# Reworked DRAM staging of the split query and key rows (plain high/low planes, stacked at load), a score lead of eight groups, and new filler matmuls in the last turn

A Trainium2 kernel in raw Bass, reviewed for correctness before it was run.

## The reference

~~~python
import numpy as np
import jax
import jax.numpy as jnp
def _softmax(x, axis=-1):
    return jax.nn.softmax(x, axis=axis)
def _gelu(x):
    return jax.nn.gelu(x, approximate=True)
def _silu(x):
    return jax.nn.silu(x)
def _sigmoid(x):
    return jax.nn.sigmoid(x)
def _layernorm(x, axis=-1, eps=1e-05):
    m = jnp.mean(x, axis=axis, keepdims=True)
    v = jnp.var(x, axis=axis, keepdims=True)
    return (x - m) / jnp.sqrt(v + eps)
def _scatter_add(tgt, idx, src, axis=0):
    return tgt.at[idx].add(src)
def _segment_sum(src, seg, n):
    return jax.ops.segment_sum(src, seg, n)
kernel_name = 'mk_prb_d1_jaxref_r8_ab6775'
def setup_inputs(seed: int=0):
    np.random.seed(seed)
    _w = jnp.asarray
    def _L0_attn_setup():
        import jax, jax.numpy as jnp
        import numpy as np
        NUM_HEADS = 16
        PAD_ID = 0.0
        key = jax.random.key(seed)
        ks = jax.random.split(key, 9)
        B, T, C = (2, 256, 128)
        x = jax.random.normal(ks[0], (B, T, C), dtype=jnp.float32)
        lim = (6.0 / (C + C)) ** 0.5
        def w(k):
            return jax.random.uniform(k, (C, C), dtype=jnp.float32, minval=-lim, maxval=lim)
        def b(k):
            return jax.random.uniform(k, (C,), dtype=jnp.float32)
        return {'x': x, 'wq_w': w(ks[1]), 'wq_b': b(ks[2]), 'wk_w': w(ks[3]), 'wk_b': b(ks[4]), 'wv_w': w(ks[5]), 'wv_b': b(ks[6]), 'wo_w': w(ks[7]), 'wo_b': b(ks[8])}
    _L0_attn_in = _L0_attn_setup()
    def _L0_ffn_setup():
        import jax, jax.numpy as jnp
        import numpy as np
        N_EXP = 8
        TOP_K = 2
        CAPACITY_FACTOR = 1.25
        key = jax.random.key(seed)
        ks = jax.random.split(key, 5)
        B, T, D = (4, 128, 128)
        H = 4 * D
        E = N_EXP
        x = jax.random.normal(ks[0], (B, T, D), jnp.float32)
        gate_w = jax.random.normal(ks[1], (D, E), jnp.float32) * 0.02
        c_fc = jax.random.normal(ks[2], (E, D, H), jnp.float32) * 0.02
        fc_bias = jnp.zeros((E, 1, H), jnp.float32)
        c_proj = jax.random.normal(ks[3], (E, H, D), jnp.float32) * 0.02
        proj_bias = jnp.zeros((E, 1, D), jnp.float32)
        return dict(x=x, gate_w=gate_w, c_fc=c_fc, fc_bias=fc_bias, c_proj=c_proj, proj_bias=proj_bias)
    _L0_ffn_in = _L0_ffn_setup()
    _d = {'L0_attn_x': _L0_attn_in['x'], 'L0_attn_wq_w': _L0_attn_in['wq_w'], 'L0_attn_wq_b': _L0_attn_in['wq_b'], 'L0_attn_wk_w': _L0_attn_in['wk_w'], 'L0_attn_wk_b': _L0_attn_in['wk_b'], 'L0_attn_wv_w': _L0_attn_in['wv_w'], 'L0_attn_wv_b': _L0_attn_in['wv_b'], 'L0_attn_wo_w': _L0_attn_in['wo_w'], 'L0_attn_wo_b': _L0_attn_in['wo_b'], 'L0_ffn_gate_w': _L0_ffn_in['gate_w'], 'L0_ffn_c_fc': _L0_ffn_in['c_fc'], 'L0_ffn_fc_bias': _L0_ffn_in['fc_bias'], 'L0_ffn_c_proj': _L0_ffn_in['c_proj'], 'L0_ffn_proj_bias': _L0_ffn_in['proj_bias']}
    _x0 = _d['L0_attn_x']
    _d['L0_attn_x'] = jax.random.normal(jax.random.fold_in(jax.random.key(seed), 1), (8, 512, 128), dtype=_x0.dtype)
    del _x0
    return _d
def reference(L0_attn_x, L0_attn_wq_w, L0_attn_wq_b, L0_attn_wk_w, L0_attn_wk_b, L0_attn_wv_w, L0_attn_wv_b, L0_attn_wo_w, L0_attn_wo_b, L0_ffn_gate_w, L0_ffn_c_fc, L0_ffn_fc_bias, L0_ffn_c_proj, L0_ffn_proj_bias):
    def _L0_attn_ref(x, wq_w, wq_b, wk_w, wk_b, wv_w, wv_b, wo_w, wo_b):
        import jax, jax.numpy as jnp
        import numpy as np
        NUM_HEADS = 16
        PAD_ID = 0.0
        B, T, C = x.shape
        H = NUM_HEADS
        Dh = C // H
        scale = Dh ** (-0.5)
        q = (x @ wq_w.T + wq_b).reshape(B, T, H, Dh)
        k = (x @ wk_w.T + wk_b).reshape(B, T, H, Dh)
        v = (x @ wv_w.T + wv_b).reshape(B, T, H, Dh)
        scores = jnp.einsum('bthd,bshd->bhts', q, k) * scale
        key_mask = (x[:, :, 0] != PAD_ID)[:, None, None, :]
        scores = jnp.where(key_mask, scores, -jnp.inf)
        attn = jax.nn.softmax(scores, axis=-1)
        out = jnp.einsum('bhts,bshd->bthd', attn, v).reshape(B, T, C)
        return out @ wo_w.T + wo_b
    def _L0_ffn_ref(x, gate_w, c_fc, fc_bias, c_proj, proj_bias):
        import jax, jax.numpy as jnp
        import numpy as np
        N_EXP = 8
        TOP_K = 2
        CAPACITY_FACTOR = 1.25
        B, T, D = x.shape
        n = B * T
        E, k = (N_EXP, TOP_K)
        cap = int(CAPACITY_FACTOR * n * k / E)
        xt = x.reshape(n, D)
        logits = xt @ gate_w
        top_logits, top_idx = jax.lax.top_k(logits, k)
        masked = jnp.full_like(logits, -jnp.inf)
        masked = masked.at[jnp.arange(n)[:, None], top_idx].set(top_logits)
        router_probs = jax.nn.softmax(masked, axis=-1)
        exp_mask = jax.nn.one_hot(top_idx, E, dtype=jnp.int32)
        exp_mask = jnp.transpose(exp_mask, (1, 0, 2))
        exp_rank = jnp.cumsum(exp_mask.reshape(k * n, E), axis=0) - 1
        exp_rank = exp_rank.reshape(k, n, E)
        exp_mask = exp_mask * (exp_rank < cap).astype(jnp.int32)
        used_capacity = jnp.sum(exp_mask, axis=(0, 1))
        exp_rank = jnp.sum(exp_mask * exp_rank, axis=-1)
        exp_weights = exp_mask.astype(x.dtype) * router_probs[None]
        rank_oh = jax.nn.one_hot(exp_rank, cap, dtype=x.dtype)
        cb_weight = jnp.einsum('kne,knc->nec', exp_weights, rank_oh)
        sec_mask = (cb_weight != 0).astype(x.dtype)
        exp_batches = jnp.einsum('nec,nd->ecd', sec_mask, xt)
        h = jnp.einsum('ecd,edh->ech', exp_batches, c_fc) + fc_bias
        h = jax.nn.gelu(h, approximate=False)
        exp_out = jnp.einsum('ech,ehd->ecd', h, c_proj) + proj_bias
        out = jnp.einsum('nec,ecd->nd', cb_weight, exp_out)
        return out.reshape(B, T, D)
    x = L0_attn_x
    xn = _layernorm(x, axis=-1)
    x = x + _L0_attn_ref(xn, L0_attn_wq_w, L0_attn_wq_b, L0_attn_wk_w, L0_attn_wk_b, L0_attn_wv_w, L0_attn_wv_b, L0_attn_wo_w, L0_attn_wo_b) + _L0_ffn_ref(xn, L0_ffn_gate_w, L0_ffn_c_fc, L0_ffn_fc_bias, L0_ffn_c_proj, L0_ffn_proj_bias)
    return x
_drawn_inputs = setup_inputs
def setup_inputs(seed=0):
    import zlib
    import numpy as np
    out = dict(_drawn_inputs(seed))
    spreads = {'L0_ffn_fc_bias': (0.0, 0.625), 'L0_ffn_proj_bias': (0.0, 0.1)}
    factors = {'L0_attn_wk_b': 8.0}
    for name, (base, spread) in spreads.items():
        noise = np.random.default_rng([zlib.crc32(name.encode()), seed]).standard_normal(out[name].shape)
        drawn = base * np.exp(spread * noise) if base else spread * noise
        out[name] = jnp.asarray(drawn.astype(out[name].dtype))
    for name, factor in factors.items():
        out[name] = (out[name] * factor).astype(out[name].dtype)
    return out
~~~

## The kernel before

This version passed the check below.

Parts that the change does not touch are left out, as marked.

~~~python
from contextlib import ExitStack
import concourse.bass as bass
from concourse import mybir
from concourse.alu_op_type import AluOpType as ALU
F32 = mybir.dt.float32
F32R = mybir.dt.float32r
I32 = mybir.dt.int32
ACT = mybir.ActivationFunctionType
AX = mybir.AxisListType
P = 128
B, T, C = 8, 512, 128
H, DH = 16, 8
E, TOPK = 8, 2
HID = 4 * C
N = B * T
CAP = int(1.25 * N * TOPK / E)
SLOTS = E * CAP
NT = N // P
TT = T // P
HC = HID // P
ST = CAP // P
SCALE = float(DH) ** -0.5
EPS = 1e-5
MASKED = -float(2 ** 100)
UH = 8
UNITS = H // UH
GROUPS = 2 * TT
GB = UNITS * GROUPS
LEAD = 7
HALVES = 2 * UNITS
QUAD = 4
STRIP = P // QUAD
ROW_MASK = 3 * DH
ROW_MAX = ROW_MASK + 1
NR_MAX, NR_EXP = ROW_MASK + 1, ROW_MASK + 3
HI, LO = (1, 0), (0, 1)
BIGSLOT = 4.0 * SLOTS
CH = [(0, 512), (512, 512), (1024, 256)]
NCH = len(CH)
KN = TOPK * NT
EXPERTS_AFTER = 3
COMBINED_BY_POOL = 4
N_CONST, N_LATER = 8, 3
WR_DMAS, LOAD_DMAS, MAX_DMAS = 4, 8, 4
ZERO_DMAS = 10
D_FIRST = (LEAD + 4) * 2
D_TURN = GB * 2 + 3
D_EXPERTS_FROM = D_FIRST + EXPERTS_AFTER * D_TURN + D_TURN
GROUPS_BEFORE = (EXPERTS_AFTER + 1) * GB + 4
COMBINED_AT = {GROUPS_BEFORE + 13 + 7 * b: b for b in range(COMBINED_BY_POOL, B - 1)}
class Count:
    def __init__(self, since=0):
        self.count, self.since = 0, since
    def step(self, k=1):
        self.count += k
        self.since += k
    def value(self, k=0):
        return self.count + k
def x_filled(b, g):
    n = b * GB + g
    experts_before = E * HC * NCH if n >= GROUPS_BEFORE else 0
    attn_turned = (n - 2) // GB if n >= 2 else 0
    return 1 + 4 * (n + 1) + (n + 3) // 4 + attn_turned + experts_before
def maxima_taken(m):
    return x_filled(0, 4 * (m - 1)) + 1 if m else 1
BETWEEN = [("rows", 0), ("rows", 1), ("results", 0), ("rows", 2), ("results", 1), ("results", 2)]
D_EXPERT = len(BETWEEN)
def rows_item(e, c):
    return D_EXPERTS_FROM + (NCH + (e - 1) * D_EXPERT + BETWEEN.index(("rows", c)) if e else c)
def results_end(e):
    return D_EXPERTS_FROM + NCH + (e + 1) * D_EXPERT - (NCH if e == E - 1 else 0)
def build(nc, x, wq, wk, wv, gate, wo, bq, bk, bv, bo, c_fc, fcb, c_proj, pjb, ident_d, prefix_d, keys_d, tail_d, out):
    with ExitStack() as ctx:
        def sb(name, shape, dt=F32):
            return ctx.enter_context(nc.sbuf_tensor(name, shape, dt))
        def ps(name, shape=(P, 512)):
            return ctx.enter_context(nc.psum_tensor(name, list(shape), F32))
        def sem(name):
            return ctx.enter_context(nc.semaphore(name))
        q_rows = nc.dram_tensor("q_rows", [B, H, ROW_MASK, T], F32, kind="Internal").ap()
        k_rows = nc.dram_tensor("k_rows", [B, H, ROW_MAX, T], F32, kind="Internal").ap()
        slot_x = nc.dram_tensor("slot_x", [SLOTS, C], F32, kind="Internal").ap()
        slot_y = nc.dram_tensor("slot_y", [SLOTS, C], F32, kind="Internal").ap()
        ident = sb("ident", [P, P])
        prefix = sb("prefix", [P, P])
        prefix_r = sb("prefix_r", [P, P], F32R)
        ones_r = sb("ones_r", [P, P], F32R)
        ones = sb("ones", [P, P])
        keys = sb("keys", [P, 2 * E])
        wq_s, wk_s, wo_s = sb("wq_s", [C, C]), sb("wk_s", [C, C]), sb("wo_s", [C, C])
        wvg_s = sb("wvg_s", [C, C + E])
        bq_s, bk_s = sb("bq_s", [C, 1]), sb("bk_s", [C, 1])
        bv_s, bo_s = sb("bv_s", [P, C]), sb("bo_s", [P, C])
        acc = sb("acc", [P, NT, C])
        xn_all = sb("xn_all", [P, NT, C])
        v_all = sb("v_all", [P, NT, C])
        K = [sb(f"K{u}", [P, 2, T], F32R) for u in range(UNITS)]
        Q = [sb(f"Q{u}", [P, 2, T], F32R) for u in range(UNITS)]
        probs = sb("probs", [P, 8, T])
# ... lines 100 to 116 left out
        hid_f = hid[:, :, :].rearrange("p a b -> p (a b)")
        parts = {(w, q): hid_f[:, (2 * w + q) * 2 * T:(2 * w + q + 1) * 2 * T].rearrange("p (s t) -> p s t", s=2)
                 for w in range(2) for q in range(2)}
        xT = [ye[:, TT * q:TT * (q + 1), :].rearrange("p n c -> p (n c)") for q in range(2)]
# ... lines 121 to 128 left out
        rstd = [sb(f"rstd{q}", [P, TT]) for q in range(2)]
        mrow = [sb(f"mrow{q}", [1, T], F32R) for q in range(2)]
        logit = sb("logit", [P, NT, E])
        top = sb("top", [P, TOPK, NT])
# ... lines 133 to 202 left out
        def rows(t, b, k=0, n=TT):
            return t[:, bass.ds(b * TT + k, n), :]
        def wait(eng, s, value):
            if value > 0:
# ... lines 207 to 218 left out
        def _(sp):
            def load_x(b):
                sp.dma_start(rows(acc, b), rows(x_v, b)).then_inc(s_xin[b], 16)
            load_x(0)
            sp.dma_start(ident[:], ident_d).then_inc(s_ident, 16)
            load_x(1)
            for t, src in ((wq_s, wq), (bq_s, bq), (wk_s, wk), (bk_s, bk)):
                sp.dma_start(t[:], src).then_inc(s_const, 16)
            sp.dma_start(wvg_s[:, 0:C], wv).then_inc(s_const, 16)
            sp.dma_start(wvg_s[:, C:C + E], gate).then_inc(s_const, 16)
            sp.dma_start(bv_s[:], bv.to_broadcast([P, C])).then_inc(s_const, 16)
            sp.dma_start(bo_s[:], bo.to_broadcast([P, C])).then_inc(s_const, 16)
            for b in range(2, B):
                load_x(b)
            for t, src in ((prefix, prefix_d), (keys, keys_d), (wo_s, wo)):
                sp.dma_start(t[:], src).then_inc(s_later, 16)
            def write_stacks(b, q):
                sp.wait_ge(s_lo, b * 2 + 2)
                for w, stack in ((0, q_rows), (1, k_rows)):
                    three = stack[b, :, 0:ROW_MASK, :].rearrange("h (c r) t -> h c (r t)", r=3)
                    sp.dma_start(three[:, :, 0:2 * T], parts[w, q].rearrange("p s t -> p (s t)")).then_inc(s_wr[b], 16)
                    sp.dma_start(three[:, :, 2 * T:3 * T], parts[w, q][:, HI[w], :]).then_inc(s_wr[b], 16)
            def load_quad(b, u, q):
                h0 = u * UH + QUAD * q
                if u == 0 and q == 0:
                    sp.wait_ge(s_wr[b], WR_DMAS * 16)
                    sp.wait_ge(s_wm[b % 2], b // 2 * 16 + 16)
                for h in range(QUAD):
                    for tile, stack, n in ((Q[u], q_rows, ROW_MASK), (K[u], k_rows, ROW_MAX)):
                        sp.dma_start(tile[STRIP * h:STRIP * h + n, q, :].bitcast(F32), stack[b, h0 + h]
                                     ).then_inc(s_load[u][q], 16)
            def max_rows(u, q, m):
                sp.wait_ge(s_xd, maxima_taken(m))
                for h in range(QUAD):
                    at = STRIP * h + ROW_MAX
                    sp.dma_start(Q[u][at:at + 2, q, :].bitcast(F32), nmT[q][2 * h:2 * h + 2, :].bitcast(F32)
                                 ).then_inc(s_nq[q], 16)
            for b in range(3):
                write_stacks(b, b % 2)
            sp.wait_ge(s_ones, 2 * UNITS)
            load_quad(0, 0, 0)
            for b in range(3, 6):
                write_stacks(b, b % 2)
            load_quad(0, 0, 1)
            for b in range(6, B):
                write_stacks(b, b % 2)
                load_quad(0, 1, b % 2)
            for q in range(2):
                max_rows(0, q, q)
            def load_rows(e):
                sp.dma_start(xe[:], slot_x_v[e]).then_inc(s_xe, 16)
            def load_expert(e):
# ... lines 271 to 273 left out
                sp.dma_start(fcb_s[q][:], fcb[e]).then_inc(s_w[q], 16)
                sp.dma_start(pjb_s[q][:], pjb[e].to_broadcast([P, C])).then_inc(s_w[q], 16)
            def experts():
                for q in range(2):
# ... lines 278 to 326 left out
                put_out(b)
            sp.wait_ge(s_out, B * 16)
        @block.gpsimd
        def _(pool):
            for tile in (*Q, *K):
                nc.gpsimd.memset(tile[:].bitcast(F32), 1.0).then_inc(s_ones, 1)
            pool.wait_ge(s_const, N_CONST * 16)
            pool.wait_ge(s_later, N_LATER * 16)
            nc.gpsimd.memset(ones_r[:].bitcast(F32), 1.0)
            nc.gpsimd.tensor_copy(prefix_r[:], prefix[:]).then_inc(s_prefix, 1)
            def front(b, q):
                pool.wait_ge(s_xn, b + 1)
                pool.wait_ge(s_xT, b + 1)
                wait(pool, s_wm[q], b // 2 * 16)
                if b > 0:
                    add_bv(b - 1)
                nc.gpsimd.tensor_scalar(mrow[q][:], xT[q][0:1, :], 0.0, MASKED, ALU.is_equal, ALU.mult).then_inc(s_mask, 1)
                pool.wait_ge(s_mask, b + 1)
                pool.dma_start(k_rows[bass.ds(b, 1), :, ROW_MASK, :], mrow[q][:, None, :].bitcast(F32).to_broadcast([1, H, T])
                               ).then_inc(s_wm[q], 16)
            def add_bv(b):
                pool.wait_ge(s_ve, b * 2 + 2)
                nc.gpsimd.tensor_tensor(rows(v_all, b), rows(v_all, b), bv_s[:, None, :].to_broadcast([P, TT, C]), ALU.add)
            each_batch(front)
            add_bv(B - 1)
            for n in range(2):
                nc.gpsimd.memset(v_aug[n][:], 0.0).then_inc(s_fill, 1)
                pool.wait_ge(s_fill, 1 + 3 * n)
                for q in range(2):
                    va = v_aug[n][:].rearrange("p j (u r) c -> p (j u) r c", u=UNITS)
                    nc.gpsimd.memset(va[:, :, 4 * q:4 * q + 4, 16 + q], 1.0).then_inc(s_fill, 1)
            steps = [0]
            def link(ins):
                ins.then_inc(s_slots, 1)
                steps[0] += 1
                pool.wait_ge(s_slots, steps[0])
            pool.wait_ge(s_ranks, 1)
            pool.wait_ge(s_scan, 1)
            flat = [t.rearrange("p n e -> p (n e)") for t in (scan[:], total[:], rank[:], hot[:].bitcast(F32))]
            link(nc.gpsimd.tensor_tensor(flat[0], flat[0], flat[1], ALU.subtract))
            link(nc.gpsimd.tensor_tensor(flat[2], flat[0], flat[2], ALU.add))
            nc.gpsimd.tensor_tensor(scan[:], hot[:].bitcast(F32), keys[:, None, E:2 * E].to_broadcast([P, KN, E]), ALU.mult)
            link(nc.gpsimd.tensor_tensor(flat[2], flat[2], flat[3], ALU.mult))
            for half in (4, 2, 1):
                nc.gpsimd.tensor_tensor(rank[:, :, 0:half], rank[:, :, 0:half], rank[:, :, half:2 * half], ALU.add)
                link(nc.gpsimd.tensor_tensor(scan[:, :, 0:half], scan[:, :, 0:half], scan[:, :, half:2 * half], ALU.add))
            r_at, r_base = rank[:, :, 0], scan[:, :, 0]
            link(nc.gpsimd.tensor_scalar(keep[:], r_at, float(CAP), None, ALU.is_lt))
            link(nc.gpsimd.tensor_tensor(slot_f[:], r_at, keep[:], ALU.mult))
            link(nc.gpsimd.tensor_tensor(slot_f[:], slot_f[:], r_base, ALU.add))
            nc.gpsimd.tensor_copy(get_i[:], slot_f[:])
            link(nc.gpsimd.tensor_scalar(put_f[:], keep[:], -BIGSLOT, BIGSLOT, ALU.mult, ALU.add))
            link(nc.gpsimd.tensor_tensor(put_f[:], put_f[:], slot_f[:], ALU.add))
            pool.wait_ge(s_prob, 1)
            nc.gpsimd.tensor_tensor(wgt[:], prob[:], keep[:], ALU.mult)
            link(nc.gpsimd.tensor_copy(put_i[:], put_f[:]))
            for b in range(B):
                pool.wait_ge(s_wr[b], WR_DMAS * 16)
            per = SLOTS * C // P // ZERO_DMAS
            nc.gpsimd.memset(hid_f[:, 0:per], 0.0).then_inc(s_fill, 1)
            pool.wait_ge(s_fill, 7)
            for h in range(ZERO_DMAS):
                pool.dma_start(slot_x.rearrange("(p h r) c -> h p (r c)", p=P, h=ZERO_DMAS)[h], hid_f[:, 0:per]
                               ).then_inc(s_zero[h % 2], 16)
                wait(pool, s_zero[1 - h % 2], (h + 1) // 2 * 16)
            pool.wait_ge(s_xn, B)
            pool.wait_ge(s_zero[(ZERO_DMAS - 1) % 2], ZERO_DMAS // 2 * 16)
            for k in range(TOPK):
                for n in range(NT):
                    col = k * NT + n
                    wait(pool, s_put[col % 2], col // 2 * 16)
                    pool.indirect_dma_start(slot_x, bass.IndirectOffsetOnAxis(ap=put_i[:, col:col + 1], axis=0),
                                            xn_all[:, n, :], None, bounds_check=SLOTS - 1, oob_is_err=False
                                            ).then_inc(s_put[col % 2], 16)
                    if col < 2 * B and col % 2 == 1:
                        b = col // 2
                        nc.gpsimd.tensor_tensor(rows(acc, b), rows(acc, b), bo_s[:, None, :].to_broadcast([P, TT, C]),
                                                ALU.add).then_inc(s_bo, 1)
            for e in range(E):
                q = e % 2
                pool.wait_ge(s_w[q], e // 2 * 64 + 64)
                wide = "p (h c) -> p h c"
                nc.gpsimd.tensor_tensor(wfc_parts[q][0][:].rearrange(wide, c=P), wfc[q][:].rearrange(wide, c=P),
                                        ones[:, None, :].to_broadcast([P, HC, P]), ALU.mult).then_inc(s_split, 1)
                pool.wait_ge(s_split, e * 2 + 1)
                nc.gpsimd.tensor_tensor(wfc_parts[q][1][:], wfc[q][:], wfc_parts[q][0][:].bitcast(F32), ALU.subtract
                                        ).then_inc(s_split, 1)
            def combine(b):
                for q in range(2):
                    pool.wait_ge(s_get[b][q], TOPK * TT // 2 * 16)
                got = xn_all[:, b * TOPK * TT:(b + 1) * TOPK * TT, :].rearrange("p (k n) c -> p k n c", k=TOPK)
                weights = wgt[:].rearrange("p (k n) -> p k n", k=TOPK)[:, :, b * TT:(b + 1) * TT]
                for k in range(TOPK):
                    last = nc.gpsimd.tensor_tensor(got[:, k], got[:, k],
                                                   weights[:, k, :, None].to_broadcast([P, TT, C]), ALU.mult)
                link(last)
                link(nc.gpsimd.tensor_tensor(rows(acc, b), rows(acc, b), got[:, 0], ALU.add))
                nc.gpsimd.tensor_tensor(rows(acc, b), rows(acc, b), got[:, 1], ALU.add).then_inc(s_comb_p, 1)
            pool.wait_ge(s_slot, E * 16 + 16)
            for b in range(B):
                for k in range(TOPK):
                    for n in range(TT):
                        col = k * NT + b * TT + n
                        if k * TT + n >= 2:
                            pool.wait_ge(s_get[b][n % 2], (k * TT + n) // 2 * 16)
                        elif b > 0:
                            pool.wait_ge(s_get[b - 1][n % 2], TOPK * TT // 2 * 16)
                        pool.indirect_dma_start(gathered(b, k * TT + n), None, slot_y,
                                                bass.IndirectOffsetOnAxis(ap=get_i[:, col:col + 1], axis=0),
                                                bounds_check=SLOTS - 1, oob_is_err=False).then_inc(s_get[b][n % 2], 16)
                        if 0 < b <= COMBINED_BY_POOL and (k, n) == (0, 2):
                            combine(b - 1)
        @block.scalar
        def _(act):
            def high(b, q):
                if b > 1:
                    act.wait_ge(s_wr[b - 2], WR_DMAS * 16)
                for w, bias in ((0, bq_s), (1, bk_s)):
                    act.wait_ge(s_qk, b * 2 + w + 1)
                    nc.scalar.activation(parts[w, q][:, HI[w], :].bitcast(F32R), bQK[w][:], ACT.Identity, bias=bias[:]
                                         ).then_inc(s_hi, 1)
            def values(b):
                for h in range(2):
                    act.wait_ge(s_vg, b * 2 + h + 1)
                    pv = bD[h][:, 0, 0:2 * (C + E)].rearrange("p (n c) -> p n c", n=2)
                    nc.scalar.copy(rows(v_all, b, 2 * h, 2), pv[:, :, 0:C])
                    nc.scalar.copy(rows(logit, b, 2 * h, 2), pv[:, :, C:C + E]).then_inc(s_ve, 1)
            def front(b, q):
                act.wait_ge(s_var, b + 1)
                if b == 0:
                    act.wait_ge(s_eps, 1)
                nc.scalar.activation(std[q][:], mv[q][:, :, 1], ACT.Sqrt, bias=eps[:]).then_inc(s_std, 1)
                if b > 0:
                    high(b - 1, 1 - q)
                    values(b - 1)
                act.wait_ge(s_tp, b + 1)
                wait(act, s_vg, (b - 1) * 2)
                wait(act, s_mask, b - 1)
# ... lines 465 to 480 left out
            def maxima(m, q):
                wait(act, s_nq[q], m // 2 * (MAX_DMAS * 16))
                taken(nc.scalar.copy(nmT[q][:], next_x()[0:8, :]))
            def group(b, g, last=False, first=False):
# ... lines 485 to 513 left out
            def experts():
                for e in range(E):
# ... lines 516 to 520 left out
                    for hc in range(HC):
                        for c, (c0, w) in enumerate(CH):
                            taken(nc.scalar.activation(hid[:, hc, c0:c0 + w], next_x()[:, 0:w], ACT.Gelu,
                                                       bias=fcb_s[q][:, hc:hc + 1]))
            fill_v(0)
            maxima(0, 0)
            for g in range(4):
                group(0, g, first=True)
            def turn(b, with_experts, last):
                for g in range(4, GB):
# ... lines 531 to 539 left out
            each_turn(turn)
        @block.vector
        def _(dve):
            chain = [0]
# ... lines 544 to 547 left out
            F = 2
            def moments(b, q):
                dve.wait_ge(s_xin[b], 16)
                for k in range(TT):
                    last = nc.vector.bn_stats(stats[q][:, k, :], rows(acc, b, k, 1).rearrange("p n c -> p (n c)"))
                last.then_inc(s_chain, 1)
                dve.wait_ge(s_chain, b * F + 1 if b == 0 else b * F)
                for k in range(TT):
                    last = nc.vector.bn_aggr(mv[q][:, k, :], stats[q][:, k, :])
                last.then_inc(s_var, 1)
            def norm(b, q):
                dve.wait_ge(s_std, b + 1)
                nc.vector.reciprocal(rstd[q][:], std[q][:]).then_inc(s_chain, 1)
                dve.wait_ge(s_chain, (b + 1) * F if b == B - 1 else (b + 1) * F + 1)
                for k in range(TT):
                    last = nc.vector.tensor_scalar(rows(xn_all, b, k, 1).rearrange("p n c -> p (n c)"),
                                                   rows(acc, b, k, 1).rearrange("p n c -> p (n c)"),
                                                   mv[q][:, k, 0:1], rstd[q][:, k:k + 1], ALU.subtract, ALU.mult)
                last.then_inc(s_xn, 1)
            def late(b, q):
                for w, bias in ((0, bq_s), (1, bk_s)):
                    dve.wait_ge(s_hi, b * 2 + w + 1)
                    nc.vector.scalar_tensor_tensor(out=parts[w, q][:, LO[w], :].bitcast(F32R), in0=bQK[w][:], scalar=bias[:],
                                                   in1=parts[w, q][:, HI[w], :], op0=ALU.add, op1=ALU.subtract).then_inc(s_lo, 1)
            def front(b, q):
                if b < B - 1:
                    moments(b + 1, 1 - q)
                norm(b, q)
                if b > 0:
                    late(b - 1, 1 - q)
            nc.vector.memset(eps[:], EPS).then_inc(s_eps, 1)
            nc.vector.memset(ones[:], 1.0).then_inc(s_slot, 16)
            moments(0, 0)
            each_batch(front)
            late(B - 1, 1)
            chain[0] = B * F
            dve.wait_ge(s_later, N_LATER * 16)
            lg = logit[:]
            hot_k = hot[:].rearrange("p (k n) e -> p k n e", k=TOPK)
            wide = [P, NT, E]
            dve.wait_ge(s_ve, 2 * B)
            for k in range(TOPK):
                link(nc.vector.tensor_reduce(top[:, k, :], lg, AX.X, ALU.max))
                link(nc.vector.tensor_tensor(r_eq[:], lg, top[:, k, :, None].to_broadcast(wide), ALU.is_equal))
                link(nc.vector.tensor_tensor(r_key[:], r_eq[:], keys[:, None, 0:E].to_broadcast(wide), ALU.mult))
                link(nc.vector.tensor_reduce(kmax[:], r_key[:], AX.X, ALU.max))
                ins = nc.vector.tensor_tensor(hot_k[:, k], r_key[:], kmax[:, :, None].to_broadcast(wide), ALU.is_equal)
                if k == TOPK - 1:
                    ins.then_inc(s_hot, 1)
                else:
                    link(ins)
                    link(nc.vector.scalar_tensor_tensor(out=lg, in0=hot_k[:, k].bitcast(F32), scalar=MASKED, in1=lg, op0=ALU.mult,
                                                        op1=ALU.add))
            nc.vector.tensor_tensor(gap[:], top[:, 1, :], top[:, 0, :], ALU.subtract).then_inc(s_gap, 1)
            d = Count()
            own = Count()
# ... lines 604 to 612 left out
            def scores_max(s):
                q, k = (s // TT) % 2, s % TT
                for pair in range(2):
                    take()
                    nc.vector.tensor_reduce(nmax[q][:, k, 2 * pair:2 * pair + 2], bank()[:], AX.X, ALU.max, negate=True
                                            ).then_inc(s_dd, 1)
                    d.step()
                if k == TT - 1:
                    dve.wait_ge(s_dd, d.value())
                    chained(nc.vector.tensor_copy(nmhl[q][:, :, :, 0], nmax[q][:]))
                    nc.vector.tensor_tensor(nmhl[q][:, :, :, 1], nmax[q][:], nmhl[q][:, :, :, 0].bitcast(F32), ALU.subtract
                                            ).then_inc(s_nm, 1)
            def normalise(u):
# ... lines 626 to 641 left out
            def experts():
                def rows_in(e, c):
                    c0, w = CH[c]
                    dve.wait_ge(s_xhi, e * NCH + c + 1)
                    nc.vector.tensor_tensor(xeT[1][:, c0:c0 + w], bank()[:, 0, 0:w], xeT[0][:, c0:c0 + w].bitcast(F32),
                                        ALU.subtract).then_inc(s_dd, 1)
                    d.step()
                def results(e, c):
# ... lines 650 to 654 left out
                    nc.vector.tensor_tensor(ye[:, k0:k0 + nk, :], bank()[:, 0, 0:w].rearrange("p (k c) -> p k c", c=C),
                                            pjb_s[e % 2][:, None, :].to_broadcast([P, nk, C]), ALU.add).then_inc(s_dd, 1)
                    d.step()
                for c in range(NCH):
# ... lines 659 to 694 left out
            chained(nc.vector.reciprocal(prob[:, 0:NT], kmax[:]))
            nc.vector.tensor_tensor(prob[:, NT:KN], prob[:, 0:NT], gap[:], ALU.mult).then_inc(s_prob, 1)
            dve.wait_ge(s_ranks, 1)
            for e in range(E):
# ... lines 699 to 719 left out
        def _(pe):
            def products(b, q):
                pe.wait_ge(s_xT, b + 1)
                pe.wait_ge(s_const, N_CONST * 16)
                for w, weights in ((0, wq_s), (1, wk_s)):
                    wait(pe, s_lo, b * 2 - 1 + w)
                    nc.tensor.matmul(bQK[w][:], weights[:], xT[q], start=True, stop=True).then_inc(s_qk, 1)
                for h in range(2):
                    wait(pe, s_ve, b * 2 - 1 + h)
                    for n in range(2):
                        k = 2 * h + n
                        last = nc.tensor.matmul(bD[h][:, 0, n * (C + E):(n + 1) * (C + E)], xT[q][:, k * P:(k + 1) * P], wvg_s[:],
                                                start=True, stop=True)
                    last.then_inc(s_vg, 1)
            def front(b, q):
# ... lines 735 to 738 left out
                for k in range(TT):
                    last = nc.tensor.transpose(bX[q][:, k * P:(k + 1) * P], rows(xn_all, b, k, 1).rearrange("p n c -> p (n c)"),
                                               ident[:])
                last.then_inc(s_tp, 1)
# ... lines 743 to 745 left out
            d = Count()
            hot_f = hot[:].rearrange("p n e -> p (n e)")
            def free():
                wait(pe, s_dd, d.value(-1))
                return bD[d.value() % 2]
            def done(ins):
                ins.then_inc(s_d, 1)
                d.step()
            def strip(tile, q, h, rows_used, cols=slice(0, T)):
                return tile[STRIP * h:STRIP * h + rows_used, q, cols]
            x = Count()
            def next_x():
                wait(pe, s_xd, x.value(-2))
                return bX[x.value() % 3]
            def filled(ins):
                ins.then_inc(s_x, 1)
                x.step()
            def scores_for_max(b, u, s, pair):
                q, k = s // TT, s % TT
                if k == 0 and pair == 0:
                    pe.wait_ge(s_load[u][q], b * (LOAD_DMAS * 16) + LOAD_DMAS * 16)
                to = free()
                for n in range(2):
                    h = 2 * pair + n
                    rows_used = slice(STRIP * h, STRIP * h + NR_MAX)
                    last = nc.tensor.matmul(to[:, n, :], Q[u][rows_used, q, k * P:(k + 1) * P], K[u][rows_used, q, :],
                                            start=True, stop=True)
                done(last)
            def maxima(m, q):
                pe.wait_ge(s_nm, m + 1)
                to = next_x()
                for k in range(TT):
                    last = nc.tensor.transpose(to[0:8, k * P:(k + 1) * P],
                                               nmhl[q][:, k, :, :].rearrange("p h s -> p (h s)").bitcast(F32), ident[:])
                filled(last)
            def scores(b, g, h):
                u, q, j = g // GROUPS, (g % GROUPS) // 4, g % 4
                if j == 0 and h == 0:
                    pe.wait_ge(s_nq[q], (b * UNITS + u) * (MAX_DMAS * 16) + MAX_DMAS * 16)
                rows_used = slice(STRIP * h, STRIP * h + NR_EXP)
                filled(nc.tensor.matmul(next_x()[:], K[u][rows_used, q, j * P:(j + 1) * P], Q[u][rows_used, q, :],
                                        start=True, stop=True))
                if h == QUAD - 1:
                    exp_done[b * GB + g] = x.value()
            exp_done = {}
            def with_v(b, g):
                u, q, j = g // GROUPS, (g % GROUPS) // 4, g % 4
# ... lines 793 to 797 left out
                for h in range(QUAD):
                    last = nc.tensor.matmul(bPV[32 * h:32 * h + 32, :], v_aug[b % 2][:, j, u * UH + QUAD * q + h, :],
                                            probs[:, (g % 2) * 4 + h, :], start=(g % GROUPS == 0),
                                            stop=(g % GROUPS == GROUPS - 1))
                last.then_inc(s_pv, 1)
            def turned(src, to, n=TT):
                for k in range(n):
                    last = nc.tensor.transpose(to[:, k * P:(k + 1) * P], src(k), ident[:])
                return last
            def output_sums(b, u):
                pe.wait_ge(s_pvo, b * UNITS + u + 1)
                done(turned(lambda k: pv_s[:, k * P:(k + 1) * P], free()[:, 0, :]))
            def project(x_since):
                pe.wait_ge(s_xd, x.value(-x_since))
                to = free()
                for k in range(TT):
                    last = nc.tensor.matmul(to[:, 0, k * P:(k + 1) * P], attnT[:, k * P:(k + 1) * P], wo_s[:], start=True,
                                            stop=True)
                done(last)
            def attn_turned(since=2):
                pe.wait_ge(s_dd, d.value(-since))
                filled(turned(lambda k: attn[:, k, :], next_x()))
            def group(b, g, last=False, first=False):
                def ahead(pair):
                    head = g + LEAD
                    if head < GB:
                        scores_for_max(b, head // UH, head % UH, pair)
                    elif not last:
                        scores_for_max(b + 1, 0, head - GB, pair)
                    else:
                        nc.tensor.matmul(free()[:, 1, :], ones_r[:], hot_f, start=True, stop=True)
                if g % 4 == 1 and not (last and g // 4 == 3):
                    maxima(b * HALVES + g // 4 + 1, (g // 4 + 1) % 2)
                scores(b, g, 0)
                ahead(0)
                scores(b, g, 1)
                ahead(1)
                scores(b, g, 2)
                if g > 0:
                    with_v(b, g - 1)
                elif not first:
                    with_v(b - 1, GB - 1)
                if g == 1 and not first:
                    output_sums(b - 1, 1)
                if g == 2 and not first:
                    attn_turned()
                if g == 3 and not first:
                    project(4)
                if g == GROUPS + 1:
                    output_sums(b, 0)
                scores(b, g, 3)
            def experts():
                def rows_in(e, c):
                    pe.wait_ge(s_xe, e * 16 + 16)
                    c0, w = CH[c]
                    done(turned(lambda k: xe[:, c0 // P + k, :], free()[:, 0, :], w // P))
                    return d.value()
                def up(e, chunks):
                    q = e % 2
                    pe.wait_ge(s_split, e * 2 + 2)
                    for hc in range(HC):
                        for c, (c0, w) in enumerate(CH):
                            if hc == 0:
                                pe.wait_ge(s_xhi, e * NCH + c + 1)
                            hi, lo = (t[:, hc * P:(hc + 1) * P] for t in wfc_parts[q])
                            to = next_x()[:, 0:w]
                            nc.tensor.matmul(to, lo, xeT[0][:, c0:c0 + w], start=True, stop=False)
                            nc.tensor.matmul(to, hi, xeT[0][:, c0:c0 + w], start=False, stop=False)
                            if hc == 0:
                                pe.wait_ge(s_dd, chunks[c])
                            filled(nc.tensor.matmul(to, hi, xeT[1][:, c0:c0 + w], start=False, stop=True))
                            gelu_done[c] = x.value()
                gelu_done = [0] * NCH
                def down(e, c):
                    c0, w = CH[c]
                    pe.wait_ge(s_xd, gelu_done[c])
                    to = free()
                    for k in range(w // P):
                        for hc in range(HC):
                            last = nc.tensor.matmul(to[:, 0, k * P:(k + 1) * P], hid[:, hc, c0 + k * P:c0 + (k + 1) * P],
                                                    wpj[e % 2][:, hc, :], start=(hc == 0), stop=(hc == HC - 1))
                    done(last)
# ... lines 880 to 892 left out
            for pair in range(2):
                scores_for_max(0, 0, 0, pair)
            pe.wait_ge(s_lo, 2 * B)
            for _ in range(6):
                nc.tensor.matmul(bPV[:], ident[:], rows(xn_all, B - 1).rearrange("p n c -> p (n c)"), start=True, stop=True)
# ... lines 898 to 900 left out
            nc.tensor.matmul(bX[1][:], prefix_r[:], hot_f, start=True, stop=True)
            nc.tensor.matmul(bPV[:], ones_r[:], hot_f, start=True, stop=True).then_inc(s_rank, 1)
            def keep_clock(n):
                for _ in range(n):
# ... lines 905 to 931 left out
def kernel(L0_attn_x, L0_attn_wq_w, L0_attn_wq_b, L0_attn_wk_w, L0_attn_wk_b, L0_attn_wv_w, L0_attn_wv_b, L0_attn_wo_w,
# ... lines 933 to 943 left out
    ins = {
# ... lines 945 to 954 left out
        "keys": np.tile(keys, (P, 1)),
# ... lines 956 to 959 left out
    for name, a in ins.items():
        a = np.ascontiguousarray(a)
        arrays[f"in_{name}"] = a
        args.append(nc.dram_tensor(f"in_{name}", a.shape, mybir.dt.from_np(a.dtype), kind="ExternalInput").ap())
    out = nc.dram_tensor("out_0", [N, C], F32, kind="ExternalOutput").ap()
# ... lines 965 to 968 left out
~~~

## The change

The query and key halves are now written to DRAM once each, as a low plane and a high plane per channel. The three-part stack (high·low, high·high, low·high) is built by the loads into Q and K, with a broadcast source for the repeated high part of Q. This drops the duplicate store and leaves one plane order for both operands. The scores for the maxima now run eight groups ahead, a whole unit, and the last turn's filler matmuls take the form of the real score products so that TensorE keeps its rhythm.

~~~diff
--- before.py
+++ after.py
@@ -25,24 +25,24 @@
 UH = 8
 UNITS = H // UH
 GROUPS = 2 * TT
 GB = UNITS * GROUPS
-LEAD = 7
+LEAD = 8
 HALVES = 2 * UNITS
 QUAD = 4
 STRIP = P // QUAD
 ROW_MASK = 3 * DH
 ROW_MAX = ROW_MASK + 1
 NR_MAX, NR_EXP = ROW_MASK + 1, ROW_MASK + 3
-HI, LO = (1, 0), (0, 1)
+HI, LO = 1, 0
 BIGSLOT = 4.0 * SLOTS
 CH = [(0, 512), (512, 512), (1024, 256)]
 NCH = len(CH)
 KN = TOPK * NT
 EXPERTS_AFTER = 3
 COMBINED_BY_POOL = 4
 N_CONST, N_LATER = 8, 3
-WR_DMAS, LOAD_DMAS, MAX_DMAS = 4, 8, 4
+WR_DMAS, LOAD_DMAS, MAX_DMAS = 2, 16, 4
 ZERO_DMAS = 10
 D_FIRST = (LEAD + 4) * 2
 D_TURN = GB * 2 + 3
 D_EXPERTS_FROM = D_FIRST + EXPERTS_AFTER * D_TURN + D_TURN
@@ -76,10 +76,10 @@
         def ps(name, shape=(P, 512)):
             return ctx.enter_context(nc.psum_tensor(name, list(shape), F32))
         def sem(name):
             return ctx.enter_context(nc.semaphore(name))
-        q_rows = nc.dram_tensor("q_rows", [B, H, ROW_MASK, T], F32, kind="Internal").ap()
-        k_rows = nc.dram_tensor("k_rows", [B, H, ROW_MAX, T], F32, kind="Internal").ap()
+        q_rows = nc.dram_tensor("q_rows", [B, H, DH, 2, T], F32, kind="Internal").ap()
+        k_rows = nc.dram_tensor("k_rows", [B, H, DH + 1, 2, T], F32, kind="Internal").ap()
         slot_x = nc.dram_tensor("slot_x", [SLOTS, C], F32, kind="Internal").ap()
         slot_y = nc.dram_tensor("slot_y", [SLOTS, C], F32, kind="Internal").ap()
         ident = sb("ident", [P, P])
         prefix = sb("prefix", [P, P])
@@ -234,20 +234,23 @@
                 sp.dma_start(t[:], src).then_inc(s_later, 16)
             def write_stacks(b, q):
                 sp.wait_ge(s_lo, b * 2 + 2)
                 for w, stack in ((0, q_rows), (1, k_rows)):
-                    three = stack[b, :, 0:ROW_MASK, :].rearrange("h (c r) t -> h c (r t)", r=3)
-                    sp.dma_start(three[:, :, 0:2 * T], parts[w, q].rearrange("p s t -> p (s t)")).then_inc(s_wr[b], 16)
-                    sp.dma_start(three[:, :, 2 * T:3 * T], parts[w, q][:, HI[w], :]).then_inc(s_wr[b], 16)
+                    sp.dma_start(stack[b, :, 0:DH].rearrange("h c s t -> h c (s t)"), parts[w, q].rearrange("p s t -> p (s t)")
+                                 ).then_inc(s_wr[b], 16)
             def load_quad(b, u, q):
                 h0 = u * UH + QUAD * q
                 if u == 0 and q == 0:
                     sp.wait_ge(s_wr[b], WR_DMAS * 16)
                     sp.wait_ge(s_wm[b % 2], b // 2 * 16 + 16)
                 for h in range(QUAD):
-                    for tile, stack, n in ((Q[u], q_rows, ROW_MASK), (K[u], k_rows, ROW_MAX)):
-                        sp.dma_start(tile[STRIP * h:STRIP * h + n, q, :].bitcast(F32), stack[b, h0 + h]
-                                     ).then_inc(s_load[u][q], 16)
+                    at = STRIP * h
+                    for start, stop, tile, src in (
+                            (0, 2 * DH, Q[u], q_rows[b, h0 + h, :, HI, :][None, :, :].to_broadcast([2, DH, T])),
+                            (2 * DH, ROW_MASK, Q[u], q_rows[b, h0 + h, :, LO, :]),
+                            (0, 2 * DH, K[u], k_rows[b, h0 + h, 0:DH].rearrange("c s t -> s c t")),
+                            (2 * DH, ROW_MAX, K[u], k_rows[b, h0 + h, :, HI, :])):
+                        sp.dma_start(tile[at + start:at + stop, q, :].bitcast(F32), src).then_inc(s_load[u][q], 16)
             def max_rows(u, q, m):
                 sp.wait_ge(s_xd, maxima_taken(m))
                 for h in range(QUAD):
                     at = STRIP * h + ROW_MAX
@@ -341,9 +344,9 @@
                 if b > 0:
                     add_bv(b - 1)
                 nc.gpsimd.tensor_scalar(mrow[q][:], xT[q][0:1, :], 0.0, MASKED, ALU.is_equal, ALU.mult).then_inc(s_mask, 1)
                 pool.wait_ge(s_mask, b + 1)
-                pool.dma_start(k_rows[bass.ds(b, 1), :, ROW_MASK, :], mrow[q][:, None, :].bitcast(F32).to_broadcast([1, H, T])
+                pool.dma_start(k_rows[bass.ds(b, 1), :, DH, HI, :], mrow[q][:, None, :].bitcast(F32).to_broadcast([1, H, T])
                                ).then_inc(s_wm[q], 16)
             def add_bv(b):
                 pool.wait_ge(s_ve, b * 2 + 2)
                 nc.gpsimd.tensor_tensor(rows(v_all, b), rows(v_all, b), bv_s[:, None, :].to_broadcast([P, TT, C]), ALU.add)
@@ -442,9 +445,9 @@
                 if b > 1:
                     act.wait_ge(s_wr[b - 2], WR_DMAS * 16)
                 for w, bias in ((0, bq_s), (1, bk_s)):
                     act.wait_ge(s_qk, b * 2 + w + 1)
-                    nc.scalar.activation(parts[w, q][:, HI[w], :].bitcast(F32R), bQK[w][:], ACT.Identity, bias=bias[:]
+                    nc.scalar.activation(parts[w, q][:, HI, :].bitcast(F32R), bQK[w][:], ACT.Identity, bias=bias[:]
                                          ).then_inc(s_hi, 1)
             def values(b):
                 for h in range(2):
                     act.wait_ge(s_vg, b * 2 + h + 1)
@@ -566,10 +569,10 @@
                 last.then_inc(s_xn, 1)
             def late(b, q):
                 for w, bias in ((0, bq_s), (1, bk_s)):
                     dve.wait_ge(s_hi, b * 2 + w + 1)
-                    nc.vector.scalar_tensor_tensor(out=parts[w, q][:, LO[w], :].bitcast(F32R), in0=bQK[w][:], scalar=bias[:],
-                                                   in1=parts[w, q][:, HI[w], :], op0=ALU.add, op1=ALU.subtract).then_inc(s_lo, 1)
+                    nc.vector.scalar_tensor_tensor(out=parts[w, q][:, LO, :].bitcast(F32R), in0=bQK[w][:], scalar=bias[:],
+                                                   in1=parts[w, q][:, HI, :], op0=ALU.add, op1=ALU.subtract).then_inc(s_lo, 1)
             def front(b, q):
                 if b < B - 1:
                     moments(b + 1, 1 - q)
                 norm(b, q)
@@ -770,8 +773,13 @@
                     rows_used = slice(STRIP * h, STRIP * h + NR_MAX)
                     last = nc.tensor.matmul(to[:, n, :], Q[u][rows_used, q, k * P:(k + 1) * P], K[u][rows_used, q, :],
                                             start=True, stop=True)
                 done(last)
+            def unused_products(pair):
+                to = free()
+                for n in range(2):
+                    at = STRIP * (2 * pair + n)
+                    nc.tensor.matmul(to[:, n, :], Q[1][at:at + NR_MAX, 1, 0:P], K[1][at:at + NR_MAX, 1, :], start=True, stop=True)
             def maxima(m, q):
                 pe.wait_ge(s_nm, m + 1)
                 to = next_x()
                 for k in range(TT):
@@ -824,9 +832,9 @@
                         scores_for_max(b, head // UH, head % UH, pair)
                     elif not last:
                         scores_for_max(b + 1, 0, head - GB, pair)
                     else:
-                        nc.tensor.matmul(free()[:, 1, :], ones_r[:], hot_f, start=True, stop=True)
+                        unused_products(pair)
                 if g % 4 == 1 and not (last and g // 4 == 3):
                     maxima(b * HALVES + g // 4 + 1, (g // 4 + 1) % 2)
                 scores(b, g, 0)
                 ahead(0)
~~~

## The check

The check is the build for the chip, then a run in the instruction-level simulator with its race detector on. The run must end, and the outputs must be finite and agree with the reference within bounds. The ways it can end:

A. it passes
B. a data race: two accesses to the same memory (SBUF, PSUM or DRAM) that nothing orders, a PSUM bank conflict among them
C. a semaphore race: a wait that different increments can meet, or an increment or clear that is not ordered with a wait and can change what the wait sees
D. deadlock or hang: instructions wait on each other for ever, whether the build finds the cycle, the simulator stops, or the run times out
E. NaN or inf turns up in an output or on the way
F. wrong values: finite, but they differ from the reference by more than the check allows
G. a read of memory that was never written or still holds another tile's data, or an access out of bounds
H. the build refuses the kernel: no space, an operand or instruction that the hardware rules do not allow, or a check of the builder such as low-precision accumulation
I. the chip stops the program with an error

## The review, before the run

**Stack layout.** `HI, LO = 1, 0` holds for both operands. `high` writes plane 1 and `late` writes plane 0 from plane 1. In the loads:
- Q rows 0–15 are the high plane twice (`to_broadcast([2, DH, T])`), and rows 16–23 are low.
- K rows 0–15 come from `"c s t -> s c t"`, so low then high. Rows 16–24 are `k_rows[b, h0 + h, :, HI, :]`, eight high rows and the mask row.

The products are hi·lo, hi·hi and lo·hi, the same set as before. Row 24 pairs the mask with Q's 1.0 from the memset. K rows 25–26 keep their ones, because loads stop at `ROW_MAX` = 25.

**Unwritten DRAM.** `k_rows[..., DH, LO, :]` is never written. It is also never read: the two-plane load takes `0:DH`, and the nine-row load takes only `HI`. Pool writes `DH, HI`, and `load_quad` waits on `s_wm` and `s_wr` before the first quad.

**DMA shapes.** Element counts agree: 16·512 against 2·8·512, 8·512, and 9·512. A `[16, T]` tile against a three-dimensional source is a shape mismatch, but the old `write_stacks` already paired `[128, 2T]` with a non-mergeable `[16, 8, 2T]` for `k_rows`. The last dimension is contiguous throughout.

**Counts.**
- `write_stacks` issues two DMAs per batch, so 32, matching `WR_DMAS * 16`. The waits in `high`, in `load_quad` and before the zero fill all use the constant.
- `load_quad` issues 4 heads × 4 DMAs = 16, so 256 per load. `scores_for_max` waits for `b * 256 + 256`, reaching 2048 at b = 7.

**LEAD = 8.** Heads run from g + 8. For g = 0–7 that is unit 1 of b; for g = 8–15 it is unit 0 of b+1.
- `D_FIRST` follows `LEAD`, and a non-final turn still has 35 items. Hence `rows_item` and `results_end` stay aligned.
- `x_filled` and `maxima_taken` do not depend on the lead.
- Half m's maxima finish at group 4m−5 and are transposed at 4m−3. `nmhl[q]` is rewritten for m+2 at 4m+3, after a PE item issued later than that transpose, so it is safe.
- Batch b+1's first quad is now needed at g = 8. Its old contents are last read at g = 3, and the max rows due meanwhile come from the transpose at g = 5.
- The other quads are needed at g = 12, then at 0 and 4 of the next batch; old data is finished at 7, 11 and 15. Each has a group of slack or more, so no cycle appears if SP loads soon after the last reader. SP's turn body is left out, so that ordering cannot be read directly.

**Filler matmuls.** `unused_products` writes both banks of `free()`, where the old filler wrote only index 1. `free()` waits for `s_dd` at d−1, so item d−2 in that buffer has been consumed entirely. DVE can only be reading the other buffer. [placeholder]

It reads Q[1] and K[1], half 1, already waited on at g = 4 of the last batch, and no later load exists. `max_rows(1, 1, 31)` may be in flight, but it writes rows 25–26 of each strip while the filler reads 0–24. The partitions are disjoint.

**Row tiles.** Pair 0 and pair 1 now put different row strips into the same bank with no semaphore between them. The Trainium skill's PSUM page says different row tiles must not access one bank at once, and leaves that to software. Here a `scores` matmul on strip 1 sits between them and must follow the strip-1 filler, which delays pair 1 by about one matmul. The skill's TensorE page also has matmuls completing in program order. The results are never read.

**Least trust.** First, the same-bank row-tile pattern in `unused_products`. Second, the omitted SP and DVE turn code, of which DVE's must express the lead through `LEAD`.

Chances: A 0.82, B 0.06, C 0.01, D 0.05, E 0.01, F 0.02, G 0.01, H 0.02, I 0.00.

Forecast: A

## The result

The version failed with a data race.

~~~text
PsumBankConflict: PSUM bank conflict (core 0): PE WRITE(bD1) and the earlier PE WRITE(bD1) both use PSUM bank 5, partitions 0-31, and nothing orders them: the earlier instruction is PE instruction #2527 and engine PE is only synchronized with PE instructions through #2520. PSUM collision: two Tensor Engine matmuls from different row tiles (stationary operands at SBUF partitions 0 and 64, tiling mode 32x128) write the same PSUM bank quadrant (partitions 0-127 and 0-127) without ordering. The PE array runs different row tiles of one tiling mode concurrently; on trn2 this is NRT error 1004 (PSUM_COLLISION) at 4 or more fp32 columns per matmul and silently wrong sums at 1-2 columns. Order the two with a semaphore wait, or put them on different banks. (neuron-cc's scheduler fences such pairs, in a pass concourse does not run; Tile serializes the accesses to each PSUM bank.)
Prior Instruction I-8318 :  PE Matmult wait:S[s_dd]>=324 out=[dt.float32@bD1_set:[[1024, 128], [1, 512]]] in=[dt.float32r@K1_set+512:[[1024, 25], [1, 512]], dt.float32r@Q1_set+512:[[1024, 25], [1, 128]]] start_tensor_calc=True stop_tensor_calc=True tile_size=(32, 128) tile_position=(0, 0) 
Current Instruction I-8323 :  PE Matmult wait:S[s_dd]>=324 out=[dt.float32@bD1_set:[[1024, 128], [1, 512]]] in=[dt.float32r@K1_set+66048:[[1024, 25], [1, 512]], dt.float32r@Q1_set+66048:[[1024, 25], [1, 128]]] start_tensor_calc=True stop_tensor_calc=True tile_size=(32, 128) tile_position=(64, 0) 
~~~

## The repair

A later version passed the same check. Against the failing version:

~~~diff
--- before.py
+++ after.py
@@ -768,22 +768,22 @@
                 if k == 0 and pair == 0:
                     pe.wait_ge(s_load[u][q], b * (LOAD_DMAS * 16) + LOAD_DMAS * 16)
                 to = free()
                 for n in range(2):
                     h = 2 * pair + n
                     rows_used = slice(STRIP * h, STRIP * h + NR_MAX)
                     last = nc.tensor.matmul(to[:, n, :], Q[u][rows_used, q, k * P:(k + 1) * P], K[u][rows_used, q, :],
                                             start=True, stop=True)
                 done(last)
-            def unused_products(pair):
+            def unused_products():
                 to = free()
                 for n in range(2):
-                    at = STRIP * (2 * pair + n)
+                    at = STRIP * n
                     nc.tensor.matmul(to[:, n, :], Q[1][at:at + NR_MAX, 1, 0:P], K[1][at:at + NR_MAX, 1, :], start=True, stop=True)
             def maxima(m, q):
                 pe.wait_ge(s_nm, m + 1)
                 to = next_x()
                 for k in range(TT):
                     last = nc.tensor.transpose(to[0:8, k * P:(k + 1) * P],
                                                nmhl[q][:, k, :, :].rearrange("p h s -> p (h s)").bitcast(F32), ident[:])
                 filled(last)
             def scores(b, g, h):
@@ -827,19 +827,19 @@
                 filled(turned(lambda k: attn[:, k, :], next_x()))
             def group(b, g, last=False, first=False):
                 def ahead(pair):
                     head = g + LEAD
                     if head < GB:
                         scores_for_max(b, head // UH, head % UH, pair)
                     elif not last:
                         scores_for_max(b + 1, 0, head - GB, pair)
                     else:
-                        unused_products(pair)
+                        unused_products()
                 if g % 4 == 1 and not (last and g // 4 == 3):
                     maxima(b * HALVES + g // 4 + 1, (g // 4 + 1) % 2)
                 scores(b, g, 0)
                 ahead(0)
                 scores(b, g, 1)
                 ahead(1)
                 scores(b, g, 2)
                 if g > 0:
                     with_v(b, g - 1)
~~~

## Why

**The lines.** In the failing version `unused_products(pair)` takes a buffer with `to = free()` and issues two matmuls from strips `at = STRIP * (2 * pair + n)`. Pair 0 uses strips starting at partitions 0 and 32. Pair 1 uses strips starting at 64 and 96.

`free()` returns `bD[d.value() % 2]`, and only `done` steps `d`. The filler never calls `done`, so both pairs get the same buffer. Bank `to[:, 0, :]` receives strip 0 and then strip 64, and bank `to[:, 1, :]` receives strip 32 and then strip 96.

**Why the real products are safe.** `scores_for_max` uses the same strips but ends in `done(last)`, so its second pair goes to the other buffer. A buffer comes back only after `wait(pe, s_dd, d.value(-1))`, which shows that VectorE has consumed the item that was in it. For two fillers in a row that wait has the same value twice, so the second wait says nothing about the first filler. Both instructions in the message carry `S[s_dd]>=324`.

**Which trip.** Up to the last turn `d` counts `D_FIRST` = 24, seven turns of 35 and 8 × 6 expert items, which makes 317. Groups 4 to 7 of the last batch add 8, giving 325. The wait is then 324 and 325 % 2 selects `bD1`, as reported. With `LEAD = 8` the filler branch begins at g = 8.

The operand offsets agree. `K1_set+512` is partition 0, half 1. `K1_set+66048` is 64·1024 + 512, which is partition 64, half 1.

**What PE has been ordered with.** Between the two fillers stands `scores(b, g, 1)`. Its `next_x()` waits for `x.value(-2)`, that is, for the item three places back to be taken. At g = 8 that item is the third score product of g = 7.

After it come four `with_v` matmuls, the last score product of g = 7, the first of g = 8, and then the strip-0 filler, seven instructions later. This is the message's "#2520" against "#2527". No wait covers the strip-0 filler, so the two writes to bank 5 are unordered.

**The old filler.** It used `ones_r[:]`, all 128 rows, so repeated fillers did not come from different row tiles.

**The repair.** Dropping `pair` and setting `at = STRIP * n` removes the fault. Every filler now puts strip 0 in bank `to[:, 0, :]` and strip 32 in bank `to[:, 1, :]`. Consecutive fillers in one bank therefore come from one row tile, and the two different row tiles of a filler go to different banks. The change at the call only follows the new signature.

This is a cure for the reported pattern rather than a silencing, since no bank is written by two different row tiles of the filler any more. It adds no semaphore.

**What has nothing to do with it.** The new DRAM layout, `HI, LO`, `WR_DMAS`, `LOAD_DMAS` and `LEAD = 8` are unchanged in the version that passed. For the filler, `LEAD` sets the group at which it starts.

**Not settled.** At g = 9 the filler and the later `output_sums` transpose use one buffer with no further `s_dd` count between them. The repaired version passed with this. The transpose uses all 128 rows, and the message speaks only of row tiles "of one tiling mode". No run above tests that pair apart.

## On a chip

The Trainium skill's PSUM page reports that two TensorE writes from different row tiles of one tiling mode into one bank and quadrant raise error 1004 at four or more fp32 columns, and these write 512, so the hazard is real and not only the checker's. Whether this pair would overlap in time is not run: the filler's values are not used, but a collision would end the execution with an error status, and the matmul `scores(b, g, 1)` between the two may keep them apart by timing that nothing guarantees.

## The review in hindsight

The review found the exact place. It stated that both pairs "put different row strips into the same bank with no semaphore between them", cited the rule and named the pattern first under least trust. It then chose A and gave B 0.06.

The step that went wrong is: "Here a `scores` matmul on strip 1 sits between them and must follow the strip-1 filler, which delays pair 1 by about one matmul." A delay was taken for an ordering. It also leaned on matmuls completing in program order, although the PSUM rule it had just cited says that software must synchronise different row tiles.

The code closes the question without a run. `scores(b, g, 1)` waits on `x.value(-2)`, an item issued before the strip-0 filler. The second `free()` repeats the first one's `s_dd` count because no `done` came between. Neither wait covers the first filler.

"The results are never read" does not help either, because the conflict is between two writes.

Its checks of the DRAM layout, the DMA counts and the lead were sound, and the repaired version passed with those parts unchanged.

## What to carry to other kernels

When a matmul uses fewer than 128 rows, note the start partition of its operands: two different row tiles of one tiling mode that write one PSUM bank and quadrant need a wait that covers the first, or an explicit drain, even though both run on TensorE. Program order, or another matmul between them, does not count as that wait. When filler work is copied from a real step, check whether the buffer counter still advances; a repeated wait for the same semaphore value, with no clear or decrement of the semaphore between, orders nothing new. The repair here gave each bank one fixed row tile among the fillers; every other writer and reader of that bank still has to be checked.
